# A change to a kernel

A Trainium2 kernel in raw Bass. Each change is traced through the code before it is run; then its result is given, and at the end why.

## The inputs

From the reference program:

~~~python
kernel_name = 'mk_hybrid_d2_jaxref_r8_0ae144'
~~~

The reference program's inputs, by name, type and shape:

~~~text
L0_attn_a_hidden_states: float32 [8, 256, 256]
L0_attn_a_Wq: float32 [2048, 256]
L0_attn_a_Wk: float32 [2048, 256]
L0_attn_a_Wv: float32 [2048, 256]
L0_attn_a_Wg: float32 [2048, 256]
L0_attn_a_Wo: float32 [256, 2048]
L0_attn_a_Ws1: float32 [16, 256]
L0_attn_a_Ws2: float32 [1024, 16]
L0_attn_a_bs2: float32 [1024]
L0_attn_a_g_norm_weight: float32 [128]
L0_attn_b_norm_w: float32 [256]
L0_attn_b_in_proj_w: float32 [3072, 256]
L0_attn_b_in_proj_b: float32 [3072]
L0_attn_b_conv_w: float32 [1536, 1, 4]
L0_attn_b_conv_b: float32 [1536]
L0_attn_b_x_proj_w: float32 [3096, 1536]
L0_attn_b_x_proj_b: float32 [3096]
L0_attn_b_A_log: float32 [24]
L0_attn_b_log2_alpha_base: float32 [24]
L0_attn_b_log2_beta: float32 [24]
L0_attn_b_surprise_ema: float32 [24]
L0_attn_b_out_proj_w: float32 [256, 1536]
L0_attn_b_out_proj_b: float32 [256]
L0_attn_b_res_gate: float32 [1]
L0_ffn_w_gate_up: float32 [2048, 256]
L0_ffn_w_proj: float32 [256, 1024]
L1_attn_a_qkv: float32 [256, 768]
L1_attn_a_o_proj: float32 [256, 256]
L1_attn_a_gamma: float32 [256]
L1_attn_a_beta: float32 [256]
L1_attn_b_w_q: float32 [256, 2048]
L1_attn_b_w_kv: float32 [256, 1024]
L1_attn_b_w_dense: float32 [2048, 256]
L1_ffn_gate_w: float32 [64, 256]
L1_ffn_w1: float32 [64, 176, 256]
L1_ffn_w2: float32 [64, 256, 176]
L1_ffn_w3: float32 [64, 176, 256]
L1_ffn_sw1: float32 [352, 256]
L1_ffn_sw2: float32 [256, 352]
L1_ffn_sw3: float32 [352, 256]
~~~

## The kernel

This version passes the check below. Parts that the changes do not touch are left out, as marked.

~~~python
from contextlib import ExitStack
import concourse.bass as bass
from concourse import mybir
F32 = mybir.dt.float32
BF16 = mybir.dt.bfloat16
F32R = mybir.dt.float32r
U32 = mybir.dt.uint32
I32 = mybir.dt.int32
ALU = mybir.AluOpType
ACT = mybir.ActivationFunctionType
AX = mybir.AxisListType
P = 128
BATCH, SEQ, D = 8, 256, 256
TILES = BATCH * SEQ // P
# ... lines 15 to 20 left out
class Steps:
    def __init__(self, engine, sem):
        self.engine, self.sem, self.base, self.n, self.first = engine, sem, 0, 0, 0
# ... lines 24 to 27 left out
    def wait(self, n):
        self.engine.wait_ge(self.sem, self.base + n)
# ... lines 30 to 37 left out
    def leave(self, rounds):
        assert self.n == self.per, (self.n, self.per)
# ... lines 40 to 43 left out
def pipelined(engine, rounds, step, per_round=None, steps=None):
# ... lines 45 to 58 left out
class Scope:
    def __init__(self, nc, layer):
        self.nc, self.layer, self.stack, self.sems = nc, layer, ExitStack(), []
# ... lines 62 to 68 left out
    def sb(self, name, shape, dt=F32):
        return self.stack.enter_context(self.nc.sbuf_tensor(f"{self.layer}_{name}", shape, dt))
    def ps(self, name, shape, dt=F32):
        return self.stack.enter_context(self.nc.psum_tensor(f"{self.layer}_{name}", shape, dt))
    def sem(self, name):
# ... lines 74 to 82 stand in the diff
        self.turns, self.sync, self.gpsimd, self.logits = turns, sync, gpsimd, logits
        self.tensor, self.scalar, self.vector = tensor, scalar, vector
class Shared:
    def __init__(self, s):
        self.x = s.sb("x", [P, TILES, D])
        self.xT = s.sb("xT", [P, KD, TILES * P])
        self.ident = s.sb("ident", [P, P])
        self.upper = s.sb("upper", [P, P])
        self.ones = s.sb("ones", [P, P])
        self.minus_half = s.sb("minus_half", [P, TILES])
        self.ssm_norm_w, self.gamma, self.beta = (s.sb(n, [P, KD]) for n in ("ssm_norm_w", "gamma", "beta"))
def setup_block(nc, g, a, x_in, load=None):
    with Scope(nc, "setup") as s:
        loaded, made, own = s.sem("x_loaded"), s.sem("constants_made"), s.sem("pool_steps")
        with nc.Block() as block:
            @block.sync
            def _(sp):
                for h in range(4):
                    t = slice(h * TILES // 4, (h + 1) * TILES // 4)
# ... lines 102 to 119 left out
NT = TILES // 2
def norm_block(nc, g, layer, second=None, scale=None, bias=None, residual=False, keep=None, load=None, make=None, then=None):
# ... lines 122 to 124 left out
    with Scope(nc, f"{layer}_norm") as s:
        stats = s.sb("stats", [P, TILES, 6])
        work = s.sb("work", [P, 9, TILES])
        xr = None if keep is not None else [s.sb(f"xr{i}", [P, D]) for i in range(ring)]
        ps = [s.ps(f"ps{i}", [P, KD, P]) for i in range(ring)] if then is None else then.turns
        stats_ready, dve_steps = s.sem("stats_ready"), s.sem("dve_steps")
# ... lines 131 to 135 left out
        def normed(t):
            return keep[:, t, :] if keep is not None else xr[t % ring][:]
        with nc.Block() as block:
# ... lines 139 to 145 left out
            def _(dve):
                st = Steps(dve, dve_steps)
                V = nc.vector
                def collect(h):
                    for t in range(h * NT, (h + 1) * NT):
                        V.bn_stats(stats[:, t, :], g.x[:, t, :]).then_inc(stats_ready, 1)
                def variance(h):
                    c = slice(h * NT, (h + 1) * NT)
                    dve.wait_ge(stats_ready, (h + 1) * NT)
# ... lines 155 to 165 left out
                def apply(h):
                    r = both if second is not None else rstd
                    dve.wait_ge(rstd_ready, h + 1)
                    for t in range(h * NT, (h + 1) * NT):
                        if keep is None:
# ... lines 171 to 179 left out
                if residual:
# ... lines 181 to 185 left out
                    dve.wait_ge(added_late, TILES - POOL_TILES)
# ... lines 187 to 235 left out
            def _(act):
                for t in range(TILES):
                    act.wait_ge(turned, t + 1)
                    if scale is None:
                        nc.scalar.activation(g.xT[:, :, t * P:(t + 1) * P], ps[t % ring][:], ACT.Copy).then_inc(stored, KD)
                        continue
                    for k in range(KD):
                        nc.scalar.activation(g.xT[:, k, t * P:(t + 1) * P], ps[t % ring][:, k, :], ACT.Identity,
                                             scale=scale[:, k:k + 1],
                                             bias=0.0 if bias is None else bias[:, k:k + 1]).then_inc(stored, 1)
                act.wait_ge(stored, TILES * KD)
                if then:
                    then.scalar(act)
def wait(engine, sem, value):
    if not (isinstance(value, int) and value <= 0):
        engine.wait_ge(sem, value)
# ... lines 252 to 263 left out
        wo = s.sb("w_out", [P, HA, D])
# ... lines 265 to 287 left out
def prep_attn_a(nc, g, s, w, w_first, wo, ws1, s1, gw, tri, stri, small, big):
    ps = [s.ps(f"ps{i}", [P, 512]) for i in range(2)]
    masked, s1_ready, s1_kept, done = (s.sem(n) for n in ("masked", "s1_ready", "s1_kept", "scaled"))
    with nc.Block() as block:
# ... lines 292 to 319 left out
        def _(act):
            act.wait_ge(masked, 7)
            for c in range(4):
                act.wait_ge(s1_ready, c + 1)
                nc.scalar.activation(s1[0:16, c * 512:(c + 1) * 512], ps[c % 2][0:16, :], ACT.Copy).then_inc(s1_kept, 1)
            act.wait_ge(s1_kept, 4)
def attn_a_block(nc, g, a, s, w, wo, ws2, s1, cos, sin, tri, stri):
# ... lines 327 to 340 left out
    og, on = (s.sb(n, [P, 2, TPB, DA]) for n in ("og", "on"))
# ... lines 342 to 356 left out
    slots_out, q_out, k_out, vg_out, sc_out, ok_out, sums_out, esT_out, qvT_out, w2_out, o_out, ogT_out, y_out = (
        s.sem(n) for n in ("slots_out", "q_out", "k_out", "vg_out", "sc_out", "ok_out", "sums_out", "esT_out", "qvT_out",
                           "w2_out", "o_out", "ogT_out", "y_out"))
    clipped, q_roped, k_roped, gs_kept, sc_masked, nmax_ready, enz_ready, qv_ready, w2_masked, og_ready, y_added = (
        s.sem(n) for n in ("clipped", "q_roped", "k_roped", "gs_kept", "sc_masked", "nmax_ready", "enz_ready", "qv_ready",
                           "w2_masked", "og_ready", "y_added"))
    es_ready, vg_kept, esT_kept, ex_ready, qvT_kept, oss_ready, ogT_high, ogT_low, wo_high, wo_low = (
        s.sem(n) for n in ("es_ready", "vg_kept", "esT_kept", "ex_ready", "qvT_kept", "oss_ready", "ogT_high", "ogT_low", "wo_high", "wo_low"))
    on_ready, eps_set, osse_ready, rstd_ready, dve_steps = (s.sem(n) for n in ("on_ready", "eps_set", "osse_ready", "rstd_ready", "dve_steps"))
    rounds = BATCH * PAIRS
# ... lines 367 to 371 left out
    with nc.Block() as block:
# ... lines 373 to 379 left out
        def _(pe):
# ... lines 381 to 383 left out
            def step(n, front, mid, late, last_):
# ... lines 385 to 393 left out
                def project(out, at_, done):
# ... lines 395 to 423 left out
                def turn_es():
                    pe.wait_ge(es_ready, m + 1)
                    wait(pe, qvT_kept, n)
                    wait(pe, y_added, n - 2)
# ... lines 428 to 454 left out
                def turn_qv():
                    pe.wait_ge(qv_ready, n + 1)
                    pe.wait_ge(esT_kept, m + 1 if front else n + 1)
                    wait(pe, y_added, n - 1)
# ... lines 459 to 482 left out
                def turn_o():
                    pe.wait_ge(og_ready, n - 1)
                    wait(pe, y_added, n - 2)
# ... lines 486 to 494 left out
                def project_out():
# ... lines 496 to 504 left out
                    last.then_inc(y_out, 1)
# ... lines 506 to 533 left out
        def _(dve):
# ... lines 535 to 540 left out
            def step(n, front, mid, late, last_):
# ... lines 542 to 569 left out
                def qv_():
# ... lines 571 to 574 left out
                    V.tensor_tensor(qv[:], exz[:], ers[:].unsqueeze(3).to_broadcast([P, TPB, 2, MA]), ALU.mult).then_inc(qv_ready, 1)
# ... lines 576 to 589 left out
                def low_ogT():
                    dve.wait_ge(ogT_high, n - 1)
                    wait(dve, y_out, n - 2)
# ... lines 593 to 597 left out
                def add():
                    b = (n - 2) % BATCH
                    dve.wait_ge(y_out, n - 1)
                    xt = g.x[:, b * TPB:(b + 1) * TPB, :].rearrange("p t d -> p (t d)")
                    V.tensor_tensor(xt, xt, Y[:], ALU.add).then_inc(y_added, 1)
# ... lines 603 to 634 left out
            dve.wait_ge(y_added, rounds)
        @block.scalar
        def _(act):
            F = nc.scalar.activation
            def split_x(b):
                at_ = slice(b * SEQ, (b + 1) * SEQ)
                F(xh[:, :, at_], g.xT[:, :, at_], ACT.Copy).then_inc(x_high, 1)
            def step(n, front, mid, late, last_):
# ... lines 643 to 664 left out
                def keep_ogT():
                    act.wait_ge(ogT_out, n - 1)
                    wait(act, y_out, n - 2)
                    F(ogT[0][:], Y[:], ACT.Copy).then_inc(ogT_high, 1)
                def split_wo(pair):
                    wait(act, y_out, (pair - 1) * BATCH)
                    F(wos[0][:, pair % 2], wo[:, 2 * pair:2 * pair + 2, :], ACT.Copy).then_inc(wo_high, 1)
                def keep_vg(t):
# ... lines 673 to 676 left out
                    F(th[t][:], VG[:, 1], ACT.Tanh, scale=0.5).then_inc(vg_kept, 1)
# ... lines 678 to 684 left out
                def keep_esT():
                    act.wait_ge(esT_out, m + 1)
                    wait(act, w2_out, m - 2)
                    F(esT[m % 3][:], T, ACT.Copy).then_inc(esT_kept, 1)
                def keep_qvT():
                    act.wait_ge(qvT_out, n + 1)
                    wait(act, w2_out, n - 1)
                    F(qvT[n % 2][:], T, ACT.Copy).then_inc(qvT_kept, 1)
# ... lines 693 to 741 left out
H_FF = 4 * D
GROUP = 64
def ternary_block(nc, g, layer, w_gate_up, w_proj, guT, wpT):
    rows = H_FF // (2 * P)
    W = rows * D
# ... lines 747 to 754 left out
    with Scope(nc, layer) as s:
# ... lines 756 to 761 left out
        w_out = [s.sb(f"w_out{i}", [P, W]) for i in two]
        ps = [s.ps(f"ps{i}", [P, W]) for i in two]
        loaded = [s.sem(f"loaded{i}") for i in range(3)]
# ... lines 765 to 770 left out
        with nc.Block() as block:
# ... lines 772 to 777 left out
            def _(act):
                F = nc.scalar.activation
                def keep(r):
                    _, u, to = whole[r]
                    act.wait_ge(turned, r + 1)
                    F(to, ps[r % 2][:].rearrange("p (u k n) -> p u k n", u=u, n=P), ACT.Copy).then_inc(stored, 1)
                def start(r):
# ... lines 785 to 787 left out
                    F(wb[i][:], w32[r % 3][:], ACT.Copy).then_inc(cast, 1)
# ... lines 789 to 793 left out
                for r in range(groups):
# ... lines 795 to 798 left out
                    F(w_out[r % 2][:], wq[r % 2][:], ACT.Copy).then_inc(out_ready, 1)
# ... lines 800 to 830 left out
def ternary_ffn_block(nc, g, layer, guT, wpT, moved, again):
    NT = 512
    CH = H_FF // P
    NU = NT // P
    rounds = TOKENS // NT
# ... lines 836 to 838 left out
    with Scope(nc, layer) as s:
# ... lines 840 to 842 left out
        th, sg = ([s.sb(f"{n}{i}", [P, NT]) for i in two] for n in ("tanh", "silu"))
# ... lines 844 to 850 left out
        (x_high, x_low, gate_out, up_out, tanh_ready, silu_ready, h_ready, high_ready, squared, low_ready, summed, ss_out,
         ssum_ready, inv_ready, y_half, y_added) = (s.sem(n) for n in (
# ... lines 853 to 858 left out
        with nc.Block() as block:
            @block.tensor
            def _(pe):
                mm = nc.tensor.matmul
                def gate_up(i):
# ... lines 864 to 866 left out
                    wait(pe, silu_ready, i - 2)
# ... lines 868 to 884 left out
                def project(i):
# ... lines 886 to 1001 left out
class HeadTable:
    def __init__(self, s):
        self.dm = s.sb("dm", [P, HTILES, 2 * HM])
        self.values = s.sb("head_values", [P, 4, HM])
        self.coef = s.sb("coef", [P, HM])
        self.ab = s.sb("alpha_base", [P, 2, HM])
KG = 3
GS = CM // KG
class ScanWeights:
    def __init__(self, a, s):
        self.a = a
        self.wx = s.sb("w_bc", [P, CM, 2, P])
        self.wz = s.sb("w_z", [P, 2, KD, P])
        self.ow = s.sb("w_out", [P, 2, D])
        self.zb = s.sb("z_bias", [P, DI])
        self.bcb = s.sb("bc_bias", [P, 2, CM])
        self.ob = s.sb("out_bias", [P, D])
        self.rg = s.sb("res_gate", [P, 1])
        self.halves = s.sb("halves", [P, 2])
        self.loaded, self.wzo_loaded = s.sem("loaded"), s.sem("w_z_out_loaded")
        self.wx_loaded = [s.sem(f"wx_loaded{k}") for k in range(KG)]
# ... lines 1023 to 1038 left out
def conv_block(nc, g, a, s, xm, half, tab, weights):
    two = range(2)
    PAD = 3
    NT = 512
# ... lines 1043 to 1055 left out
    dve_steps = s.sem("dve_steps")
# ... lines 1057 to 1066 left out
    with nc.Block() as block:
# ... lines 1068 to 1090 left out
        def _(pe):
            def project(c):
# ... lines 1093 to 1121 left out
        def _(act):
# ... lines 1123 to 1126 left out
            def begin(c):
# ... lines 1128 to 1135 left out
                F(acc[c % RA][:], xp[i][:, :, 0:SEQ], ACT.Identity, scale=cw[:, c, 0:1], bias=cb[:, c:c + 1]).then_inc(begun, 1)
            def tanh(c):
                act.wait_ge(taps_done, c + 1)
                wait(act, gated, c - 1)
                F(th[c % 2][:], acc[c % RA][:], ACT.Tanh).then_inc(th_done, 1)
            def keep_high(c):
                act.wait_ge(gated, c + 1)
                F(xm[0][:, c, :], xg[c % 2][:].rearrange("p b n -> p (b n)"), ACT.Copy).then_inc(high_done, 1)
            for c in range(CM + 2):
# ... lines 1145 to 1150 left out
                if c == 3:
                    act.wait_ge(clamped, 2)
                    F(ab[:, 1, :], hv[:, 1, :], ACT.Exp, scale=LN2).then_inc(exps, 1)
                    F(coef[:], hv[:, 2, :], ACT.Exp, scale=LN2).then_inc(exps, 1)
            for i in two:
                act.wait_ge(tab_out, i + 1)
                F(dmT[:, i * NT:(i + 1) * NT], pt[i][:], ACT.Identity, bias=bt[:]).then_inc(tab_kept, 1)
# ... lines 1158 to 1215 left out
def scan_block(nc, g, a, s, xm, tab, half, weights):
# ... lines 1217 to 1219 left out
    loaded, wzo_loaded, wx_loaded = weights.loaded, weights.wzo_loaded, weights.wx_loaded
# ... lines 1221 to 1223 left out
    asked, exp_done, surprise_ready = s.sem("act_asked"), s.sem("exp_done"), s.sem("surprise_ready")
# ... lines 1225 to 1257 left out
    dve_steps, act_steps, pool_steps = s.sem("dve_steps"), s.sem("act_steps"), s.sem("pool_steps")
    rounds = CM * HB
# ... lines 1260 to 1273 left out
    with nc.Block() as block:
# ... lines 1275 to 1331 left out
        def _(pe):
            mm, tr = nc.tensor.matmul, nc.tensor.transpose
            pe.wait_ge(loaded, 5 * 16)
            def round_(n, p, tail, back, front, split, fresh):
# ... lines 1336 to 1387 left out
                def outputs(u):
# ... lines 1389 to 1396 left out
                    if u == 1:
                        last.then_inc(y_out, 1)
# ... lines 1399 to 1439 left out
        def _(act):
# ... lines 1441 to 1443 left out
            def split_high(pair, k, used, count):
                act.wait_ge(wx_loaded[k], (pair + 1) * 16)
                wait(act, used, count)
                F(group(ws[0], k), group(wx, k), ACT.Copy).then_inc(w_high[k], 1)
            split_high(0, 0, None, 0)
            act.wait_ge(asked, 1)
            F(t2, t1, ACT.Exp, scale=-1.0).then_inc(exp_done, 1)
# ... lines 1451 to 1454 left out
            act.wait_ge(asked, 2)
            F(t2, t1, ACT.Exp).then_inc(exp_done, 1)
            def round_(n, p, tail, back, front, split, fresh):
                m, q = n + 1, 1 - p
                if tail:
                    act.wait_ge(yzT_out, n)
                    F(yzT[:], pY[:, 0:SEQ], ACT.Copy).then_inc(yzT_kept, 1)
# ... lines 1462 to 1466 left out
                if front:
                    act.wait_ge(z_kept, m + 1)
                    F(zth[:], zt[:], ACT.Tanh, scale=0.5).then_inc(z_tanh, 1)
                if split:
                    split_high(m // HB + 1, 1, wx_used[1], m + 1)
                if front:
# ... lines 1473 to 1480 left out
                    F(xt[q][:], pG[:], ACT.Copy).then_inc(xt_kept, 1)
# ... lines 1482 to 1485 left out
        def _(dve):
# ... lines 1487 to 1492 left out
            V.tensor_tensor(t1, t1, dt, ALU.max).then_inc(asked, 1)
# ... lines 1494 to 1497 left out
            V.tensor_tensor(t1, t1, tab.values[:, 0, :].unsqueeze(1).to_broadcast([P, HTILES, HM]), ALU.mult).then_inc(asked, 1)
# ... lines 1499 to 1503 left out
            V.tensor_tensor(surprise, surprise, tab.coef[:].unsqueeze(1).to_broadcast([P, HTILES, HM]), ALU.mult).then_inc(surprise_ready, 1)
# ... lines 1505 to 1510 left out
            def round_(n, p, tail, back, front, split, fresh):
# ... lines 1512 to 1539 left out
                if back:
                    for u in range(2):
# ... lines 1542 to 1549 left out
                        wait(dve, y_out, n)
# ... lines 1551 to 1561 left out
                if back:
                    dve.wait_ge(y_out, n + 1)
# ... lines 1564 to 1578 left out
        loaded, made = s.sem("loaded"), s.sem("made")
# ... lines 1580 to 1589 left out
def small_attn_block(nc, g, s, wqkv, wo, neg, loaded, made):
# ... lines 1591 to 1607 left out
    (x_copied, q_out, q_kept, k_out, k_kept, v_out, v_kept, s_out, s_masked, max_ready, exp_ready,
     pr_ready, pT_out, pT_kept, c_out, c_kept, y_out, y_added) = (sems(n) for n in (
         "x_copied", "q_out", "q_kept", "k_out", "k_kept", "v_out", "v_kept", "s_out", "s_masked", "max_ready",
         "exp_ready", "pr_ready", "pT_out", "pT_kept", "c_out", "c_kept", "y_out", "y_added"))
    dve_steps, act_steps = s.sem("dve_steps"), s.sem("act_steps")
    rounds = BATCH // 2
    with nc.Block() as block:
# ... lines 1615 to 1624 left out
        def _(pe):
            mm = nc.tensor.matmul
            pe.wait_ge(loaded, 32)
            def round_(r):
                for u in two:
# ... lines 1630 to 1638 left out
                    pe.wait_ge(y_added[u], r)
# ... lines 1640 to 1667 left out
                for u in two:
# ... lines 1669 to 1673 left out
                    last.then_inc(y_out[u], 1)
# ... lines 1675 to 1678 left out
        def _(act):
            st = Steps(act, act_steps)
            F = nc.scalar.activation
            def round_(r):
                st.enter(r, 2)
                for u in two:
                    act.wait_ge(q_out[u], r + 1)
                    F(qkT[u][:, 0:2, :], QK[u][:], ACT.Copy, scale=D ** -0.5).then_inc(q_kept[u], 1)
                    act.wait_ge(k_out[u], r + 1)
                    F(qkT[u][:, 2:4, :], QK[u][:], ACT.Copy).then_inc(k_kept[u], 1)
                    act.wait_ge(v_out[u], r + 1)
                    act.wait_ge(c_out[u], r)
                    F(v[u][:], V_[u][:], ACT.Copy).then_inc(v_kept[u], 1)
# ... lines 1692 to 1696 left out
                for u in two:
                    act.wait_ge(pT_out[u], r + 1)
                    F(pT[u][:], M[u][:], ACT.Copy).then_inc(pT_kept[u], 1)
                for u in two:
                    act.wait_ge(c_out[u], r + 1)
                    F(cT[u][:], C[u][:], ACT.Copy).then_inc(c_kept[u], 1)
# ... lines 1703 to 1707 left out
        def _(dve):
            st = Steps(dve, dve_steps)
            V = nc.vector
            dve.wait_ge(made, 2)
            def round_(r):
# ... lines 1713 to 1725 left out
                for u in two:
                    dve.wait_ge(y_out[u], r + 1)
                    xt = g.x[:, ds((r * 2 + u) * TPB, TPB), :]
                    V.tensor_tensor(xt, xt, V_[u][:], ALU.add).then_inc(y_added[u], 1)
# ... lines 1730 to 1733 left out
            for u in two:
                dve.wait_ge(y_added[u], rounds)
NE, TOPK, CAP, HE = 64, 6, 128, 176
HS = 2 * HE
TOKENS = BATCH * SEQ
SUMS = 2
def moe_layer(nc, g, a, layer, dram, out=None):
    xn_rows, x_rows = dram
    with Scope(nc, layer) as s:
        idx = s.sb("token_of_slot", [P, NE], U32)
        weights = ExpertWeights(nc, a, s)
        with Scope(nc, f"{layer}_first") as f:
            xn = f.sb("xn", [P, TILES, D + NE])
            route = route_parts(nc, g, a, f, xn, xn_rows, x_rows, idx, weights)
            norm_block(nc, g, layer, keep=xn[:, :, 0:D], then=route)
        experts_block(nc, g, a, f"{layer}_exp", xn_rows, idx, x_rows, weights)
        sum_block(nc, g, f"{layer}_sum", x_rows, out)
WEIGHTS = 16
W2_ROWS = 96
class ExpertWeights:
    def __init__(self, nc, a, s):
        self.nc, self.a = nc, a
        self.w13 = [s.sb(f"w13_{i}", [P, KD, 2 * HE]) for i in range(WEIGHTS)]
        self.w2 = [s.sb(f"w2_{i}", [W2_ROWS, 2, D]) for i in range(WEIGHTS)]
        self.loaded = [s.sem(f"w_loaded{i}") for i in range(WEIGHTS)]
# ... lines 1759 to 1762 left out
def route_parts(nc, g, a, s, xn, xn_rows, x_rows, idx, weights):
    U = TILES // 2
    two = range(2)
    gwT = s.sb("gate_w", [P, KD, NE])
    zrow = s.sb("zero_rows", [P, D + NE])
    order = s.sb("order", [P, U * P])
    slot = s.sb("slot", [P, 1])
    nm, sm, rs = (s.sb(n, [P, TILES]) for n in ("nmax", "sum", "rsum"))
    e, sc, left = (s.sb(n, [P, U, 2, NE]) for n in ("e", "scores", "left"))
    mask = s.sb("mask", [P, U, 2, NE])
    top = s.sb("top", [P, TILES, 8])
    val = [s.sb(f"val{i}", [P, U * P]) for i in two]
    found = s.sb("found", [P, CAP])
    merged = s.sb("merged", [NE, CAP])
    filler = s.sb("filler", [P, NE])
    R = [s.ps(f"R{r}", [P, 512]) for r in two]
    (loaded, pads, made, scores_ready, stored, logits_out, max_ready, exp_ready, mask_ready, mask_turned, val_ready,
     found_ready, moved, merged_ready, merged_turned, idx_ready) = (s.sem(n) for n in (
         "loaded", "pads", "made", "scores_ready", "stored", "logits_out", "max_ready", "exp_ready", "mask_ready",
         "mask_turned", "val_ready", "found_ready", "moved", "merged_ready", "merged_turned", "idx_ready"))
    dve_steps = s.sem("dve_steps")
    shared = shared_expert(nc, g, a, s)
# ... lines 1785 to 1801 stand in the diff
        G.memset(zrow[:], 0.0).then_inc(made, 1)
        for r in two:
            pool.wait_ge(made, r + 1)
            G.iota(order[r * NE:(r + 1) * NE, :], pattern=[[-1, U * P]], base=TOKENS - r * U * P, channel_multiplier=0,
                   allow_small_or_imprecise_dtypes=True).then_inc(made, 1)
# ... lines 1807 to 1809 left out
    def logits(pe, t):
        r, u = divmod(t, U)
# ... lines 1812 to 1817 left out
    def tensor(pe):
        mm, tr = nc.tensor.matmul, nc.tensor.transpose
        shared.gate_up(pe, 0, 0)
        shared.gate_up(pe, 0, 1)
# ... lines 1822 to 1826 left out
        for j in range(2, shared.chunks):
            shared.gate_up(pe, 0, j)
        for c in range(shared.rounds):
            for u in range(shared.tiles):
                shared.project(pe, c, u)
                if u < shared.chunks and c + 1 < shared.rounds:
                    shared.gate_up(pe, c + 1, u)
        pe.wait_ge(found_ready, 1)
        pe.wait_ge(val_ready, 2)
        mm(R[0][0:NE, 0:CAP], g.ident[:, NE:2 * NE], found[:], start=True, stop=True).then_inc(moved, 1)
        pe.wait_ge(merged_ready, 1)
        tr(R[1][:, 0:NE], merged[:], g.ident[0:NE, 0:NE]).then_inc(merged_turned, 1)
    def scalar(act):
        F = nc.scalar.activation
        for r in two:
            act.wait_ge(max_ready, r + 1)
            for u in range(U):
# ... lines 1844 to 1852 stand in the diff
        def softmax_max(r):
            dve.wait_ge(logits_out, r + 1)
            V.tensor_reduce(nm[:, r * U:(r + 1) * U], R[r][:].rearrange("p (u e) -> p u e", e=NE), AX.X, ALU.max,
                            negate=True).then_inc(max_ready, 1)
        def scores(r):
# ... lines 1858 to 1860 left out
            st.done(V.tensor_tensor(sc[:, :, r, :], e[:, :, r, :], rs[:, c].unsqueeze(2).to_broadcast([P, U, NE]), ALU.mult))
            V.tensor_copy(xn[:, c, D:D + NE], sc[:, :, r, :]).then_inc(scores_ready, 1)
        def choose(r):
            for u in range(U):
                st.mark(V.max(top[:, r * U + u, :], sc[:, u, r, :]))
            st.wait(st.n)
            st.done(V.memset(top[:, r * U:(r + 1) * U, TOPK:8], 2.0))
# ... lines 1868 to 1891 stand in the diff
                top8 = out[:, n * 8:(n + 1) * 8]
                largest = V.max(top8, values[n % 2][:, n * 8:width])
                if n == CAP // 8 - 1:
                    largest.then_inc(ready, 1)
                    return
# ... lines 1897 to 1908 left out
        dve.wait_ge(made, 4)
        V.tensor_scalar(mask[:], left[:], 0.0, None, ALU.is_lt).then_inc(mask_ready, 1)
        dve.wait_ge(mask_turned, 1)
        for r in two:
            half = slice(r * 512, (r + 1) * 512)
# ... lines 1914 to 1920 stand in the diff
        dve.wait_ge(merged_turned, 1)
        st.done(V.tensor_scalar(filler[:], R[1][:, 0:NE], 0.0, slot[:, 0:1], ALU.is_equal, ALU.mult))
# ... lines 1923 to 1929 stand in the diff
    parts = [(c * P, min(P, HS - c * P)) for c in range(3)]
    CH, UT = len(parts), NT // P
    w13 = s.sb("sw13", [P, KD, 2 * HS])
    w2 = s.sb("sw2", [P, 3, D])
    hT = [s.sb(f"shared_hT{i}", [P, CH, NT]) for i in range(2)]
    th = [s.sb(f"shared_tanh{i}", [P, NT]) for i in range(2)]
    sg = [s.sb(f"shared_silu{i}", [P, NT]) for i in range(2)]
# ... lines 1937 to 1944 stand in the diff
        sp.dma_start(w13[:], a["sw13T"].rearrange("(k p) n -> p k n", p=P)).then_inc(loaded, 16)
        for c, (at, m) in enumerate(parts):
            sp.dma_start(w2[0:m, c, :], a["sw2T"][at:at + m, :]).then_inc(loaded, 16)
    def gate_up(pe, c, j):
        at, size = parts[j]
        n = c * CH + j
        pe.wait_ge(loaded, 64)
        wait(pe, h_ready, n - 1)
        for bank, first in ((gate[n % 2], at), (up[n % 2], HS + at)):
            for k in range(KD):
                last = nc.tensor.matmul(bank[0:size, :], w13[:, k, first:first + size], g.xT[:, k, c * NT:(c + 1) * NT],
                                        start=(k == 0), stop=(k == KD - 1))
        last.then_inc(gateup_ready, 1)
# ... lines 1958 to 1964 stand in the diff
        last.then_inc(y_ready, 1)
    def tanh(act, c, j):
        at, size = parts[j]
        n = c * CH + j
        act.wait_ge(gateup_ready, n + 1)
        wait(act, silu_ready, n - 1)
        nc.scalar.activation(th[n % 2][0:size, :], gate[n % 2][0:size, :], ACT.Tanh, scale=0.5).then_inc(tanh_ready, 1)
    def hidden(dve, c, j):
        at, size = parts[j]
        n = c * CH + j
        dve.wait_ge(tanh_ready, n + 1)
        wait(dve, h_ready, n - 1)
        nc.vector.scalar_tensor_tensor(out=sg[n % 2][0:size, :], in0=th[n % 2][0:size, :], scalar=1.0,
                                       in1=gate[n % 2][0:size, :], op0=ALU.add, op1=ALU.mult).then_inc(silu_ready, 1)
# ... lines 1979 to 1990 stand in the diff
    two = range(2)
    HH = HE // 2
    with Scope(nc, layer) as s:
        w13, w2, w_loaded = weights.w13, weights.w2, weights.loaded
        xe = [s.sb(f"xe{i}", [P, D + NE]) for i in range(GATHERED)]
# ... lines 1996 to 2000 left out
        out = [s.sb(f"out{u}", [P, D]) for u in range(OUTS)]
        X = [s.ps(f"X{u}", [P, KD, P]) for u in two]
        H = [s.ps(f"H{u}", [P, 2 * HE]) for u in two]
        W = [s.ps(f"W{u}", [P, 2, P]) for u in two]
# ... lines 2005 to 2017 stand in the diff
                for i in range(OUTS):
                    sp.wait_ge(stored[i], 16 * (NE // OUTS))
            @block.gpsimd
            def _(pool):
                def gather(e):
                    wait(pool, y_kept, e - GATHERED + 1)
                    nc.gpsimd.indirect_dma_start(
                        out=xe[e % GATHERED][:], out_offset=None, in_=xn_rows,
                        in_offset=bass.IndirectOffsetOnAxis(ap=idx[:, e:e + 1], axis=0),
                        bounds_check=TOKENS + CAP - 1, oob_is_err=False).then_inc(gathered[e % GATHERED], 16)
                def add(e):
                    pool.wait_ge(y_kept, e + 1)
                    if e >= SUMS:
                        pool.wait_ge(stored[(e - SUMS) % OUTS], 16 * ((e - SUMS) // OUTS + 1))
                    nc.gpsimd.indirect_dma_start(
                        out=x_rows[e % SUMS], out_offset=bass.IndirectOffsetOnAxis(ap=idx[:, e:e + 1], axis=0),
# ... lines 2034 to 2040 stand in the diff
                    add(e)
            @block.tensor
            def _(pe):
                mm, tr = nc.tensor.matmul, nc.tensor.transpose
                def turn_x(e):
                    pe.wait_ge(gathered[e % GATHERED], 16 * (e // GATHERED + 1))
                    wait(pe, x_kept, e - 1)
                    for k in range(KD):
                        last = tr(X[e % 2][:, k, :], xe[e % GATHERED][:, k * P:(k + 1) * P], g.ident[:])
                    last.then_inc(x_out, 1)
                def gate_up(e):
                    pe.wait_ge(w_loaded[e % WEIGHTS], 32 * (e // WEIGHTS + 1))
                    pe.wait_ge(x_kept, e + 1)
                    wait(pe, hh_ready, e - 1)
                    for k in range(KD):
                        last = mm(H[e % 2][:], xeT[e % 2][:, k, :], w13[e % WEIGHTS][:, k, :], start=(k == 0), stop=(k == KD - 1))
                    last.then_inc(h_out, 1)
                def turn_h(e):
                    pe.wait_ge(hh_ready, e + 1)
                    wait(pe, w_kept, e - 1)
                    for i in two:
                        last = tr(W[e % 2][0:HH, i, :], hh[e % 2][:, i * HH:(i + 1) * HH], g.ident[:])
                    last.then_inc(w_out, 1)
                def project(e):
                    pe.wait_ge(w_kept, e + 1)
                    wait(pe, y_kept, e - 1)
                    for i in two:
                        last = mm(Yp[e % 2][:], hT[e % 2][:, i, :], w2[e % WEIGHTS][0:HH, i, :], start=(i == 0), stop=(i == 1))
                    last.then_inc(y_out, 1)
                turn_x(0)
                turn_x(1)
                gate_up(0)
                for e in range(NE + 1):
                    if e + 1 < NE:
                        gate_up(e + 1)
# ... lines 2076 to 2079 left out
                    if e >= 1:
                        project(e - 1)
            @block.scalar
            def _(act):
                F = nc.scalar.activation
                def keep_x(e):
                    act.wait_ge(x_out, e + 1)
                    wait(act, h_out, e - 1)
                    F(xeT[e % 2][:], X[e % 2][:], ACT.Copy).then_inc(x_kept, 1)
                def tanh(e):
                    act.wait_ge(h_out, e + 1)
                    wait(act, hh_ready, e - 1)
                    F(th[e % 2][:], H[e % 2][:, 0:HE], ACT.Tanh, scale=0.5).then_inc(th_ready, 1)
                def keep_h(e):
                    act.wait_ge(w_out, e + 1)
                    wait(act, y_out, e - 1)
                    F(hT[e % 2][:], W[e % 2][0:HH], ACT.Copy).then_inc(w_kept, 1)
                keep_x(0)
                keep_x(1)
                tanh(0)
                for e in range(NE):
                    if e + 1 < NE:
                        tanh(e + 1)
# ... lines 2103 to 2106 left out
            def _(dve):
                st = Steps(dve, dve_steps)
                V = nc.vector
                def hidden(e):
                    dve.wait_ge(th_ready, e + 1)
                    st.done(V.scalar_tensor_tensor(out=sg[e % 2][:], in0=th[e % 2][:], scalar=1.0, in1=H[e % 2][:, 0:HE],
                                                   op0=ALU.add, op1=ALU.mult))
                    wait(dve, w_out, e - 1)
                    V.tensor_tensor(hh[e % 2][:], sg[e % 2][:], H[e % 2][:, HE:2 * HE], ALU.mult).then_inc(hh_ready, 1)
                def gated(e):
                    dve.wait_ge(y_out, e + 1)
                    wait(dve, stored[e % OUTS], 16 * (e // OUTS))
                    V.tensor_scalar(out[e % OUTS][:], Yp[e % 2][:], xe[e % GATHERED][:, D + e:D + e + 1], 0.5,
                                    ALU.mult, ALU.mult).then_inc(y_kept, 1)
                hidden(0)
                for e in range(NE + 1):
                    if e + 1 < NE:
                        hidden(e + 1)
                    if e >= 1:
                        gated(e - 1)
def sum_block(nc, g, layer, x_rows, out=None):
    QT = TILES // 4
    with Scope(nc, layer) as s:
        part = [s.sb(f"part{i}", [P, TILES, D]) for i in range(SUMS - 1)]
        summed, stored = s.sem("summed"), s.sem("stored")
        loaded = [s.sem(f"loaded{q}") for q in range(4)]
        with nc.Block() as block:
            @block.sync
            def _(sp):
                for q in range(4):
                    for to, rows in zip([g.x] + part, x_rows):
                        sp.dma_start(to[:, q * QT:(q + 1) * QT, :],
                                     rows[q * QT * P:(q + 1) * QT * P, :].rearrange("(t p) d -> p t d", p=P)).then_inc(loaded[q], 16)
                if out is not None:
                    tiles = out.rearrange("b (u p) d -> p (b u) d", p=P)
                    for q in range(4):
                        sp.wait_ge(summed, (q + 1) * (SUMS - 1))
                        sp.dma_start(tiles[:, q * QT:(q + 1) * QT, :], g.x[:, q * QT:(q + 1) * QT, :]).then_inc(stored, 16)
                    sp.wait_ge(stored, 16 * 4)
                sp.wait_ge(summed, 4 * (SUMS - 1))
            @block.vector
            def _(dve):
                for q in range(4):
                    dve.wait_ge(loaded[q], 16 * SUMS)
                    for i in range(SUMS - 1):
                        wait(dve, summed, q * (SUMS - 1) + i if i else 0)
# ... lines 2153 to 2163 left out
        loaded, made = s.sem("loaded"), s.sem("made")
# ... lines 2165 to 2179 left out
def gqa_block(nc, g, s, wq, wkv, wd, neg, idb, loaded, made):
# ... lines 2181 to 2203 left out
    k_out, k_kept, v_out, v_kept, y_out, y_added = (s.sem(n) for n in (
        "k_out", "k_kept", "v_out", "v_kept", "y_out", "y_added"))
    dve_steps, act_steps = s.sem("dve_steps"), s.sem("act_steps")
    rounds = BATCH * NG
# ... lines 2208 to 2210 left out
    with nc.Block() as block:
        @block.tensor
        def _(pe):
# ... lines 2214 to 2216 left out
            def round_(n, back, front):
# ... lines 2218 to 2275 left out
                def dense(h):
# ... lines 2277 to 2279 left out
                    if first:
                        wait(pe, y_added, n // NG)
# ... lines 2282 to 2286 left out
                    if last_group and h == HPG - 1:
                        last.then_inc(y_out, 1)
# ... lines 2289 to 2320 left out
        def _(act):
# ... lines 2322 to 2324 left out
            for k in range(KD):
                F(wqs[0][:, k], wq[:, k], ACT.Copy).then_inc(w_high, 1)
                F(wkvs[0][:, k], wkv[:, k], ACT.Copy).then_inc(w_high, 1)
            def round_(n, back, front):
# ... lines 2329 to 2331 left out
                def keep_q(j):
                    act.wait_ge(q_out[j], m + 1)
                    wait(act, s_out[HPG - 1], m - 1)
                    F(qT[q][j][:], Q[j][:], ACT.Copy, scale=DG ** -0.5).then_inc(q_kept[j], 1)
                def keep_v(t):
                    act.wait_ge(v_out, 2 * b + t + 1)
                    wait(act, c_out[HPG - 1], (b - 1) * NG)
                    F(v[b % 2][t][:].rearrange("p a c -> p (a c)"), KV[:], ACT.Copy).then_inc(v_kept, 1)
                def keep_k():
                    act.wait_ge(k_out, m + 1)
                    wait(act, s_out[HPG - 1], m - 1)
                    F(kT[q][:], KV[:, 0:SEQ], ACT.Copy).then_inc(k_kept, 1)
# ... lines 2344 to 2349 left out
                def keep_c(h):
                    act.wait_ge(c_out[h], n + 1)
                    F(cT[h][0][:], M[h][:, 0:2, :].rearrange("p a c -> p (a c)"), ACT.Copy).then_inc(c_high[h], 1)
                def split_wd():
                    at = slice(n * HPG, (n + 1) * HPG)
                    F(wds[0][:, at], wd[:, at], ACT.Copy).then_inc(wd_high, 1)
# ... lines 2356 to 2383 left out
        def _(dve):
# ... lines 2385 to 2391 left out
            def round_(n, back, front):
# ... lines 2393 to 2430 left out
                if n % NG == NG - 1:
                    b = n // NG
                    dve.wait_ge(y_out, b + 1)
                    xt = g.x[:, b * TPB:(b + 1) * TPB, :]
                    V.tensor_tensor(xt, xt, Y[:], ALU.add).then_inc(y_added, 1)
            run(round_)
            dve.wait_ge(y_added, BATCH)
# ... lines 2438 to 2446 left out
def build(nc, a, out, layers=LAYERS):
    with Scope(nc, "all") as s:
# ... lines 2449 to 2451 left out
        xn_rows = nc.dram_tensor("xn_rows", (TOKENS + CAP, D + NE), F32).ap()
# ... lines 2453 to 2458 left out
        for layer in ("L0_ffn", "L0_attn_b", "L0_ffn2"):
# ... lines 2460 to 2464 left out
            with Scope(nc, f"{layer}_weights") as f:
# ... lines 2466 to 2472 left out
                def keep(pool):
                    for t, r in zip((guT, wpT), (gu_rows, wp_rows)):
                        pool.dma_start(r, t[:].rearrange("p a c -> p (a c)")).then_inc(moved, 16)
# ... lines 2476 to 2548 left out
~~~

## The check

Each version is built for the chip and then run in the instruction-level simulator with its race detector on. The run must end, and the outputs must be finite and agree with the reference within bounds. A version can fail by a data race, a semaphore race, a deadlock, NaN or inf, wrong values, a read of memory that it has not written, or a refusal by the build. The simulator fills memory that was never written with NaN and refuses most reads of bytes that still belong to an earlier tile. The race detector takes semaphore waits and drains, with what follows from them, as order. Queue order serves between TensorE's matmuls and transposes, except in the row-tile case below; on another engine it does not order a compute instruction's write after an earlier compute instruction's read, whatever the distance. It also counts as data races, when nothing orders them, two engines on one PSUM bank and 32-partition quadrant, reads included; two matmuls from different row tiles of one tiling mode into one bank and quadrant; and two Pool instructions in which different Q7 cores both read or both write the same 16 partitions, the cores being counted from each operand's start partition. A wait on an engine's compute instruction covers its earlier compute instructions. Most reads of SBUF or PSUM bytes last written under another tensor's name are refused, padding included.

## Change 1, to the kernel above

~~~diff
--- before.py
+++ after.py
@@ -74,9 +74,9 @@
         self.sems.append(self.nc.alloc_semaphore(name=f"{self.layer}_{name}"))
         return self.sems[-1]
 class SharedParts:
-    def __init__(self, sync, gate_up, project, tanh, hidden, add, y_added, turns, rounds, tiles, chunks):
+    def __init__(self, sync, gate_up, project, tanh, hidden, keep, store, all_stored, turns, rounds, tiles, chunks):
         self.sync, self.gate_up, self.project, self.tanh = sync, gate_up, project, tanh
-        self.hidden, self.add, self.y_added = hidden, add, y_added
+        self.hidden, self.keep, self.store, self.all_stored = hidden, keep, store, all_stored
         self.turns, self.rounds, self.tiles, self.chunks = turns, rounds, tiles, chunks
 class RouteParts:
     def __init__(self, turns, sync, gpsimd, logits, tensor, scalar, vector):
@@ -1785,17 +1785,19 @@
     def sync(sp):
         sp.dma_start(gwT[:], a["gate_wT"].rearrange("(k p) n -> p k n", p=P)).then_inc(loaded, 16)
         shared.sync(sp)
+        sp.dma_start(x_rows[0][0:TOKENS, :].rearrange("(t p) d -> p t d", p=P), g.x[:]).then_inc(pads, 16)
         sp.wait_ge(made, 4)
         sp.dma_start(xn_rows[TOKENS:TOKENS + CAP, :], zrow[:]).then_inc(pads, 16)
-        sp.dma_start(x_rows[0][TOKENS:TOKENS + CAP, :], zrow[:, 0:D]).then_inc(pads, 16)
-        for rows in x_rows[1:]:
-            sp.dma_start(rows.rearrange("(t p) d -> p t d", p=P),
-                         zrow[:, 0:D].unsqueeze(1).to_broadcast([P, TILES + 1, D])).then_inc(pads, 16)
+        for rows in x_rows:
+            sp.dma_start(rows[TOKENS:TOKENS + CAP, :], zrow[:, 0:D]).then_inc(pads, 16)
         sp.wait_ge(scores_ready, 2)
         sp.dma_start(xn_rows[0:TOKENS, :].rearrange("(t p) d -> p t d", p=P), xn[:]).then_inc(stored, 16)
         for e_ in range(WEIGHTS):
             weights.load(e_)
-        sp.wait_ge(pads, 16 * (1 + SUMS))
+        for c in range(shared.rounds):
+            shared.store(sp, c, x_rows[1])
+        shared.all_stored(sp)
+        sp.wait_ge(pads, 16 * (2 + SUMS))
         sp.wait_ge(stored, 16)
     def gpsimd(pool):
         G = nc.gpsimd
@@ -1844,9 +1846,13 @@
                 t = r * U + u
                 last = F(e[:, u, r, :], R[r][:, u * NE:(u + 1) * NE], ACT.Exp, bias=nm[:, t:t + 1], accum_out=sm[:, t:t + 1])
             last.then_inc(exp_ready, 1)
+        for j in range(shared.chunks):
+            shared.tanh(act, 0, j)
         for c in range(shared.rounds):
-            for j in range(shared.chunks):
-                shared.tanh(act, c, j)
+            for u in range(shared.tiles):
+                shared.keep(act, c, u)
+                if u < shared.chunks and c + 1 < shared.rounds:
+                    shared.tanh(act, c + 1, u)
     def vector(dve):
         st = Steps(dve, dve_steps)
         V = nc.vector
@@ -1868,24 +1874,12 @@
             for u in range(U):
                 st.mark(V.match_replace(left[:, u, r, :], top[:, r * U + u, :], sc[:, u, r, :], -1.0))
             st.wait(st.n)
-        steps_each = shared.tiles + shared.chunks
-        beside_steps = shared.chunks + steps_each * (shared.rounds - 1) + shared.tiles
+        hidden_steps = shared.chunks * shared.rounds
         asked, done = [0], [0]
-        def shared_step(i):
-            if i < shared.chunks:
-                shared.hidden(dve, 0, i)
-                return
-            c, q = divmod(i - shared.chunks, steps_each)
-            if c == shared.rounds - 1:
-                shared.add(dve, c, q)
-            elif q % 2 == 0:
-                shared.add(dve, c, q // 2)
-            else:
-                shared.hidden(dve, c + 1, q // 2)
         def beside():
             asked[0] += 1
-            while done[0] * 30 < beside_steps * asked[0]:
-                shared_step(done[0])
+            while done[0] * 27 < hidden_steps * asked[0] and done[0] < hidden_steps:
+                shared.hidden(dve, *divmod(done[0], shared.chunks))
                 done[0] += 1
         def descend(values, width, out, ready):
             for n in range(CAP // 8):
@@ -1914,7 +1908,7 @@
             V.tensor_tensor(val[0][:, half], R[r][:], order[:, half], ALU.mult).then_inc(val_ready, 1)
         dve.wait_ge(val_ready, 2)
         descend(val, U * P, found, found_ready)
-        assert done[0] == beside_steps
+        assert done[0] == hidden_steps
         dve.wait_ge(found_ready, 1)
         dve.wait_ge(moved, 1)
         V.tensor_tensor(merged[:], found[0:NE, :], R[0][0:NE, 0:CAP][:, ::-1], ALU.max).then_inc(merged_ready, 1)
@@ -1923,7 +1917,6 @@
         V.scalar_tensor_tensor(out=idx[:], in0=filler[:], scalar=float(TOKENS), in1=R[1][:, 0:NE],
                                op0=ALU.add, op1=ALU.subtract).then_inc(idx_ready, 1)
         dve.wait_ge(idx_ready, 1)
-        dve.wait_ge(shared.y_added, TILES)
     return RouteParts(turns=shared.turns, sync=sync, gpsimd=gpsimd, logits=logits, tensor=tensor, scalar=scalar, vector=vector)
 def shared_expert(nc, g, a, s):
     NT = 512
@@ -1937,8 +1930,10 @@
     gate = [s.ps(f"shared_gate{i}", [P, NT]) for i in range(2)]
     up = [s.ps(f"shared_up{i}", [P, NT]) for i in range(2)]
     y = [s.ps(f"shared_y{i}", [P, D]) for i in range(2)]
-    loaded, silu_ready, gateup_ready, tanh_ready, h_ready, y_ready, y_added = (s.sem(f"shared_{n}") for n in (
-        "loaded", "silu_ready", "gateup_ready", "tanh_ready", "h_ready", "y_ready", "y_added"))
+    loaded, silu_ready, gateup_ready, tanh_ready, h_ready, y_ready, y_kept = (s.sem(f"shared_{n}") for n in (
+        "loaded", "silu_ready", "gateup_ready", "tanh_ready", "h_ready", "y_ready", "y_kept"))
+    y_stored = [s.sem(f"shared_y_stored{i}") for i in range(2)]
+    kept = [s.sb(f"shared_kept{i}", [P, UT, D]) for i in range(2)]
     rounds = TILES // UT
     turns = [bank[:, 0:D].rearrange("p (k n) -> p k n", n=P) for bank in y + up]
     def sync(sp):
@@ -1958,7 +1953,7 @@
     def project(pe, c, u):
         n = c * UT + u
         pe.wait_ge(h_ready, (c + 1) * CH)
-        wait(pe, y_added, n - 1)
+        wait(pe, y_kept, n - 1)
         for j, (at, size) in enumerate(parts):
             last = nc.tensor.matmul(y[n % 2][:], hT[c % 2][0:size, j, u * P:(u + 1) * P], w2[0:size, j, :],
                                     start=(j == 0), stop=(j == CH - 1))
@@ -1979,12 +1974,19 @@
         dve.wait_ge(silu_ready, n + 1)
         wait(dve, y_ready, (c - 1) * UT)
         nc.vector.tensor_tensor(hT[c % 2][0:size, j, :], sg[n % 2][0:size, :], up[n % 2][0:size, :], ALU.mult).then_inc(h_ready, 1)
-    def add(dve, c, u):
+    def keep(act, c, u):
         n = c * UT + u
-        dve.wait_ge(y_ready, n + 1)
-        nc.vector.scalar_tensor_tensor(out=g.x[:, n, :], in0=y[n % 2][:], scalar=0.5, in1=g.x[:, n, :],
-                                       op0=ALU.mult, op1=ALU.add).then_inc(y_added, 1)
-    return SharedParts(sync=sync, gate_up=gate_up, project=project, tanh=tanh, hidden=hidden, add=add, y_added=y_added, turns=turns,
+        act.wait_ge(y_ready, n + 1)
+        wait(act, y_stored[c % 2], 16 * (c // 2))
+        nc.scalar.activation(kept[c % 2][:, u, :], y[n % 2][:], ACT.Copy, scale=0.5).then_inc(y_kept, 1)
+    def store(sp, c, rows):
+        sp.wait_ge(y_kept, (c + 1) * UT)
+        sp.dma_start(rows[c * NT:(c + 1) * NT, :].rearrange("(t p) d -> p t d", p=P), kept[c % 2][:]).then_inc(y_stored[c % 2], 16)
+    def all_stored(sp):
+        for i in range(2):
+            sp.wait_ge(y_stored[i], 16 * rounds // 2)
+    return SharedParts(sync=sync, gate_up=gate_up, project=project, tanh=tanh, hidden=hidden, keep=keep, store=store,
+                       all_stored=all_stored, turns=turns,
                        rounds=rounds, tiles=UT, chunks=CH)
 def experts_block(nc, g, a, layer, xn_rows, idx, x_rows, weights):
     GATHERED, OUTS = 8, 4
@@ -2005,13 +2007,12 @@
         Yp = [s.ps(f"Y{u}", [P, D]) for u in two]
         gathered = [s.sem(f"gathered{i}") for i in range(GATHERED)]
         stored = [s.sem(f"stored{i}") for i in range(OUTS)]
-        x_out, x_kept, h_out, th_ready, hh_ready, w_out, w_kept, y_out, y_kept, x_moved, dve_steps = (
+        x_out, x_kept, h_out, th_ready, hh_ready, w_out, w_kept, y_out, y_kept, dve_steps = (
             s.sem(n) for n in ("x_out", "x_kept", "h_out", "th_ready", "hh_ready", "w_out", "w_kept",
-                               "y_out", "y_kept", "x_moved", "dve_steps"))
+                               "y_out", "y_kept", "dve_steps"))
         with nc.Block() as block:
             @block.sync
             def _(sp):
-                sp.dma_start(x_rows[0][0:TOKENS, :].rearrange("(t p) d -> p t d", p=P), g.x[:]).then_inc(x_moved, 16)
                 for e in range(WEIGHTS, NE):
                     sp.wait_ge(y_out, e - WEIGHTS + 1)
                     weights.load(e)
@@ -2034,7 +2035,6 @@
                         in_=out[e % OUTS][:], in_offset=None, compute_op=ALU.add).then_inc(stored[e % OUTS], 16)
                 for e in range(GATHERED - 2):
                     gather(e)
-                pool.wait_ge(x_moved, 16)
                 for e in range(NE):
                     if e + GATHERED - 2 < NE:
                         gather(e + GATHERED - 2)
~~~

### Trace

**Step 1. The hunks in order.**
- `SharedParts`: the fields `add, y_added` go; `keep, store, all_stored` come.
- Route `sync`: g.x goes to `x_rows[0][0:TOKENS]` early (`pads`). Both `x_rows` get only their pad rows zeroed. Four stores go to `x_rows[1]`, then `all_stored`, and the final `pads` wait becomes 16 * (2 + SUMS).
- Route `scalar`: the tanh calls are interleaved with `keep`.
- Route `vector`: `beside` issues only `hidden`, at ratio 27 over 12 steps. The assertion changes and the final `y_added` wait goes.
- `shared_expert`: semaphores `y_kept` and `y_stored[2]`, SBUF `kept[2]` of [P, UT, D]. `project` waits on `y_kept`. `add` becomes `keep`, and `store` and `all_stored` are new.
- `experts_block`: `x_moved`, its DMA and the Pool wait go.

**Step 2. Arithmetic of the result.** Formerly x_rows[0] = x + 0.5·y and x_rows[1] = 0, before the expert additions. Now x_rows[0] = x and x_rows[1] = 0.5·y. `sum_block` loads x_rows[0] into g.x and x_rows[1] into `part[0]` and sums them, so the total is the same apart from fp32 rounding. Layout: tile n = 4c + u holds tokens 128n to 128n+127. `kept[c % 2][:, u, :]` goes to row c*512 + u*128 + p under "(t p) d -> p t d". For c = 3, u = 3 that is rows 1920 to 2047, the last token tile.

**Step 3. Are all bytes of x_rows written before the accumulating DMAs read them?** Rows 0 to 2047 of x_rows[0] come from g.x. Rows 0 to 2047 of x_rows[1] come from c = 0..3 times 512 rows. Rows 2048 to 2175 of both come from `zrow`, 128 rows of 256. The writes are disjoint, so none needs order against another. SUMS = 2 leaves no third buffer without tokens.

**Step 4. Completion before the experts.** `pads` receives g.x, the xn_rows pad and two x_rows pads: 4 * 16 = 64, and the wait is 16 * 4 = 64, the total. Each `y_stored[i]` receives stores c = i and i + 2, 32 in all; `16 * rounds // 2` with rounds = 4 is 32. SP therefore leaves the block only after all of this data landed. Pool's first `add` then relies on the block boundary, as its gather of `xn_rows` does after `sp.wait_ge(stored, 16)`. The removed `x_moved` guarded a DMA that no longer exists there.

**Step 5. Can g.x change under its early DMA?** `moe_layer` calls `norm_block` with `keep` and without `residual`. The normalised values go to `keep[:, t, :]`, which is xn. The only writer of g.x in this region was `add`, now removed. The next writer is `sum_block`, after the `pads` wait and two block ends. Earlier writers end on waits such as `dve.wait_ge(y_added, rounds)`. The concurrent `bn_stats` only reads.

**Step 6. kept, ACT against the DMA.** c = 0 and 1 skip the wait, because the value is 0. c = 2 waits `y_stored[0]` >= 16, which store 0 alone can supply: store 2 needs `y_kept` >= 12, after c = 2's keeps. c = 3 is the same on `y_stored[1]`. Only one transfer per semaphore is in flight, so a partial count of two DMAs cannot satisfy it. On the other side, store c waits `y_kept` >= 4, 8, 12, 16, and those increments sit on the ACT writes. This also waits out ACT's last instructions.

**Step 7. The y banks.** `project` n waits y_kept >= n - 1. For n = 2 that is 1, meaning keep 0 has read y[0]; for n = 15 it is 14, covering keep 13 on y[1]. Keep n waits y_ready >= n + 1. Could y[0] and y[1] share a bank? Under the passing code project 1 ran unordered beside add 0's read of y[0], which the detector would have flagged. Their shapes and PSUM allocation order are untouched. The ACT read of fp32 PSUM into fp32 SBUF with Copy and a constant scale is legal, and small attention uses the same form.

**Step 8. Do ACT, PE, DVE and SP form a cycle?** ACT: t0 t1 t2, k0, t3, k1, t4, k2, t5, k3, then k4, t6. PE after gate_up 2: p0, g3, p1, g4, p2, g5, p3, p4.
- t2 needs silu_ready 1, from DVE hidden 0; g2 needs h_ready 1. Both are available.
- p0 needs h_ready 3, then k0 runs. g3 needs h_ready 2, and t3 needs gateup_ready 4 and silu_ready 2.
- DVE hidden 3 needs tanh_ready 4, which needs k0 and g3.
- g5 needs h_ready 4, meaning hidden 3. It comes after p2, which needs y_kept 1. ACT may stand at t4 or k2 meanwhile, and neither is needed by hidden 3.
- p4 needs h_ready 6 and y_kept 3. Hidden 6 (c = 2) needs y_ready 4, meaning p3, which needs y_kept 2.
- k8 (c = 2) needs store 0. SP passes `scores_ready` 2, made by DVE after softmax work that ACT does before t0, then the weight loads, then y_kept 4.
- Last: hidden 11, p12 to p15, k12 to k15, store 3. Nothing in hidden waits on PE's `found_ready` work, which follows p15; DVE's wait on `moved` comes after all 12 hidden steps.
No cycle appears.

**Step 9. Other reused buffers.** th[n % 2] is guarded by silu_ready n - 1, sg by h_ready n - 1, gate and up by h_ready n - 1 in `gate_up`, and hT by y_ready (c-1)*4. All count the same steps as before. h_ready still totals 12.

**Step 10. The assertion on `done`.** Old: step 28 issues when 27*30 < 28*asked, so asked reached at least 29. New: step 12 issues when 11*27 = 297 < 12*asked, asked = 25. The cap stops at 12, so `divmod` never exceeds (3, 2).

**Step 11. Did the removed additions order the descent's max and match_replace?** The calling lines are left out. Under the old ratio ceil(28*a/30) gives 14 for a = 14 and for a = 15, so call 15 issued nothing and the check still passed. Call 30, if reached, was empty too. The descent's own order hence did not come from a step inside every `beside`. At the end, `dve.wait_ge(idx_ready, 1)` covers earlier DVE work, so dropping `y_added` loses nothing.

**Step 12. Space.** kept adds 2*4*256*4 = 8192 bytes. Printed tensors live in this scope: shared g about 34,400; expert weights 16*4864 = 77,824; idx 256; xn 20,480; route tensors about 32,500; shared weights 8704, hT 12,288, th and sg 8192; norm 960. That is about 195,600, and with kept about 203,800. The Trainium skill's SBUF page gives about 208 KiB usable, 212,992, leaving about 9 KiB. The top scope's left-out lines could take some of that. Semaphores rise by one here, and the names are unique.

**Step 13. Weighing.** No printed line yields a fault. The riskiest new access is ACT's write into `kept[c % 2]` for c = 2 against the DMA of c = 0, closed by `wait(act, y_stored[c % 2], 16 * (c // 2))`. The remaining doubt is SBUF space and the left-out Pool lines. The forecast is that the version will pass.

Verdict before the run: it passes the check (chance of passing: 87 in 100).

### Result

The version passed the check. It also gave the right result on a Trainium2 chip.

## Why change 1 passed

A near version failed with a semaphore race:

~~~text
SemaphoreRace: Activation (I-24898) waits for semaphore $140 moe1_first_shared_y_stored >= 16, which can be met by SP (I-24250) (incremented it to 16) and also by SP (I-24252) (incremented it to 32): on hardware the wait may pass after either.
~~~

From that version to this one:

~~~diff
--- before.py
+++ after.py
@@ -1931,6 +1931,7 @@
     up = [s.ps(f"shared_up{i}", [P, NT]) for i in range(2)]
     y = [s.ps(f"shared_y{i}", [P, D]) for i in range(2)]
-    loaded, silu_ready, gateup_ready, tanh_ready, h_ready, y_ready, y_kept, y_stored = (s.sem(f"shared_{n}") for n in (
-        "loaded", "silu_ready", "gateup_ready", "tanh_ready", "h_ready", "y_ready", "y_kept", "y_stored"))
+    loaded, silu_ready, gateup_ready, tanh_ready, h_ready, y_ready, y_kept = (s.sem(f"shared_{n}") for n in (
+        "loaded", "silu_ready", "gateup_ready", "tanh_ready", "h_ready", "y_ready", "y_kept"))
+    y_stored = [s.sem(f"shared_y_stored{i}") for i in range(2)]
     kept = [s.sb(f"shared_kept{i}", [P, UT, D]) for i in range(2)]
     rounds = TILES // UT
@@ -1977,11 +1978,12 @@
         n = c * UT + u
         act.wait_ge(y_ready, n + 1)
-        wait(act, y_stored, 16 * (c - 1))
+        wait(act, y_stored[c % 2], 16 * (c // 2))
         nc.scalar.activation(kept[c % 2][:, u, :], y[n % 2][:], ACT.Copy, scale=0.5).then_inc(y_kept, 1)
     def store(sp, c, rows):
         sp.wait_ge(y_kept, (c + 1) * UT)
-        sp.dma_start(rows[c * NT:(c + 1) * NT, :].rearrange("(t p) d -> p t d", p=P), kept[c % 2][:]).then_inc(y_stored, 16)
+        sp.dma_start(rows[c * NT:(c + 1) * NT, :].rearrange("(t p) d -> p t d", p=P), kept[c % 2][:]).then_inc(y_stored[c % 2], 16)
     def all_stored(sp):
-        sp.wait_ge(y_stored, 16 * rounds)
+        for i in range(2):
+            sp.wait_ge(y_stored[i], 16 * rounds // 2)
     return SharedParts(sync=sync, gate_up=gate_up, project=project, tanh=tanh, hidden=hidden, keep=keep, store=store,
                        all_stored=all_stored, turns=turns,
~~~

The place most easily broken is the reuse of `kept[0]`: ACT's keep for c = 2 overwrites the buffer that store 0 still reads. `wait(act, y_stored[c % 2], 16 * (c // 2))` asks `y_stored[0]` for 16. Store 0 alone can supply it, since store 2 waits for `y_kept` >= 12, which needs the c = 2 keeps that sit behind this wait. c = 3 and `y_stored[1]` repeat this.

The near version had one semaphore and `wait(act, y_stored, 16 * (c - 1))`. At c = 2 that also asks for 16, but store 1 needs only `y_kept` >= 8, reached before that wait, so stores 0 and 1 can be in flight together. The message names this: a wait >= 16 that SP I-24250 or SP I-24252 can meet. They bring the count to 16 and to 32, so they are the first two DMAs on that semaphore, stores 0 and 1. The skill's DMA page gives the deciding rule: a DMA's 16 are separate engine completions, so two DMAs in flight on one semaphore can fill a count before the earlier has landed. It asks for one semaphore per in-flight slot.

The other replacements hold too: `pads` reaches 64 and each `y_stored` 32 before the block ends, so `x_rows` is complete before the experts' accumulating DMAs, and no instruction in the block writes `g.x` any more.

The trace in hindsight. The forecast was right. Step 6 decided it, with the very reason the near version's message gives. A slip, in step 12: "Semaphores rise by one here". In the route scope, `y_kept` replaces `y_added` and two `y_stored` are added, so the rise is two; it is one only net of `x_moved`, which belonged to the experts' scope. These counts hold on recounting: 64 for `pads`, 32 per `y_stored`, 12 hidden steps by call 25, about 203,800 bytes. Step 11 inferred around left-out calling lines, and step 12 could not total SBUF because top-scope lines are left out; the pass settles both, as it does step 7's inference that `y[0]` and `y[1]` do not share a bank.

To carry over. When a double-buffered SBUF tile is drained by DMAs, check for each reuse wait whether the next buffer's DMA can already be in flight on the same semaphore without being ordered after the completion that the wait counts; if so, that order mends the wait, and so does a semaphore per buffer, with the second DMA on each held back until the reuse wait has passed or the first DMA has completed.
